# Graph convolution layers followed by gated-expert and mixture-of-experts feed-forward layers

A Trainium2 kernel in raw Bass, and a series of changes to it. Each change is traced through the code, then its result is given.

The kernel builds dense edge-weight and edge-count matrices in DRAM from the edge list, then streams them through a five-slot `ring` in three message passes over five blocks of 640 nodes. In each pass the tensor engine interleaves the streams of block `s` with the dense steps of block `s - 1`; `side_ready[k]` announces a step's PSUM result and `side_taken[k]`, preset to `STEPS[k]`, counts its evacuation. The vector engine does sums and norms in `z`, `x_nodes` and `moe_acc` and the gate arithmetic, the scalar engine does activations and transposed copies, and GpSimd computes the reciprocal roots. Between vector instructions that depend on each other, a `Chain` semaphore, a drain or a wait on another counted semaphore supplies the order. The last loop adds eight experts per block into `moe_acc`, copies it into `x_nodes`, and the sync engine stores each block after `block_done`.

## The inputs

The reference program's inputs, by name, type and shape:

~~~text
x: float32 [3125, 256]
src: int32 [100000]
dst: int32 [100000]
edge_weight: float32 [100000]
L0_gnn_W1: float32 [256, 256]
L0_gnn_b1: float32 [256]
L0_gnn_g1: float32 [256]
L0_gnn_be1: float32 [256]
L0_gnn_W2: float32 [256, 256]
L0_gnn_b2: float32 [256]
L0_gnn_g2: float32 [256]
L0_gnn_be2: float32 [256]
L0_gnn_Wp: float32 [256, 256]
L0_gnn_bp: float32 [256]
L0_ffn_sW1: float32 [256, 256]
L0_ffn_sb1: float32 [256]
L0_ffn_sW2: float32 [256, 128]
L0_ffn_sb2: float32 [128]
L0_ffn_sW3: float32 [128, 256]
L0_ffn_sb3: float32 [256]
L0_ffn_eW1: float32 [4, 256, 128]
L0_ffn_eb1: float32 [4, 128]
L0_ffn_eW2: float32 [4, 128, 64]
L0_ffn_eb2: float32 [4, 64]
L0_ffn_eW3: float32 [4, 64, 256]
L0_ffn_eb3: float32 [4, 256]
L0_ffn_gW: float32 [256, 4]
L0_ffn_gb: float32 [4]
L1_gnn_W1: float32 [256, 256]
L1_gnn_b1: float32 [256]
L1_gnn_W2: float32 [256, 256]
L1_gnn_b2: float32 [256]
L1_ffn_router_w: float32 [8, 256]
L1_ffn_w1: float32 [8, 256, 256]
L1_ffn_b1: float32 [8, 256]
L1_ffn_w2: float32 [8, 256, 256]
L1_ffn_b2: float32 [8, 256]
~~~

## The kernel

This version passes the check below. Parts that the changes do not touch are left out, as marked.

~~~python
from contextlib import ExitStack
import concourse.bass as bass
from concourse import mybir
ALU = mybir.AluOpType
ACT = mybir.ActivationFunctionType
F32 = mybir.dt.float32
BF16 = mybir.dt.bfloat16
I32 = mybir.dt.int32
AX = mybir.AxisListType.X
ds = bass.ds
P = 128
NODES = 3125
TILES = -(-NODES // P)
PADDED = TILES * P
LAST = NODES - (TILES - 1) * P
D = 256
KD = D // P
EPS = 1e-5
SUPER = 5
SUPERS = TILES // SUPER
SCOLS = SUPER * P
SUB = SCOLS // 2
QUADS = 5
UNITS = TILES // QUADS
EDGES = 100000
CHUNKS = -(-EDGES // P)
CROWS = -(-CHUNKS // P)
CPAD = CROWS * P
FULL_CHUNKS = EDGES // P
TAIL = EDGES - FULL_CHUNKS * P
TCOLS = CHUNKS + 2
NO_NODE = 10000.0
WIN = 8
WINDOWS = PADDED // WIN
WGROUP = 100
WGROUPS = WINDOWS // WGROUP
WCOLS = TILES * WIN
UCOLS = SUB // 2
UWINS = UCOLS // WIN
BUNITS = PADDED // UCOLS
OH = 4
EXPERTS = 4
PAIRS = EXPERTS // 2
EH1, EH2 = 128, 64
SH2 = 128
MOES = 8
PASSES = 3
STEPS = (1, 5, 4)
OPERANDS = (0, 4, 2)
ITEMS = 18
NORMS = 1 + 5 * SUPERS
ENGINES = 5
COMPUTERS = 3
class Chain:
    def __init__(self, eng, sem):
        self.eng, self.sem, self.base, self.n = eng, sem, 0, 0
    def signal(self, ins):
        ins.then_inc(self.sem, 1)
        self.n += 1
    def wait(self):
        self.eng.wait_ge(self.sem, self.base + self.n)
    def done(self, ins):
        self.signal(ins)
        self.wait()
    def loop(self, i, steps):
        self.entered, self.steps = self.base + self.n, steps
        self.base, self.n = self.entered + i * steps, 0
    def end_loop(self, count):
        assert self.n == self.steps, (self.n, self.steps)
        self.base, self.n = self.entered + count * self.steps, 0
def build_program(nc, a, out, last_stage=99):
    with ExitStack() as ctx:
        def sb(name, shape, dt=F32):
            return ctx.enter_context(nc.sbuf_tensor(name, shape, dt))
        def sem(name):
            return ctx.enter_context(nc.semaphore(name))
        weight_dram = nc.dram_tensor("weight_matrix", [2 * SUPERS, P, TILES, SUB], F32).ap()
        count_dram = nc.dram_tensor("count_matrix", [2 * SUPERS, P, TILES, SUB], F32).ap()
# ... lines 79 to 102 left out
        def early_at(start, *shape):
            n = 1
            for d in shape:
                n *= d
            ap = early[:, start:start + n]
            if len(shape) == 2:
                ap = ap.rearrange("p (a b) -> p a b", a=shape[0])
            if len(shape) == 3:
                ap = ap.rearrange("p (a b c) -> p a b c", a=shape[0], b=shape[1])
            return ap
# ... lines 113 to 125 left out
        def sheet(buf, at, *shape):
            n = 1
            for d in shape:
                n *= d
            ap = buf[:, at:at + n]
            if len(shape) == 2:
                ap = ap.rearrange("p (a b) -> p a b", a=shape[0])
            return ap
# ... lines 134 to 151 left out
        ps = ctx.enter_context(nc.psum_tensor("ps", [P, 8, 512], F32))
# ... lines 153 to 156 left out
        def raw(n):
            return ring_flat[:, n * CPAD:(n + 1) * CPAD]
# ... lines 159 to 163 left out
        def table(n):
            return act_c_flat[:, n * TCOLS:(n + 1) * TCOLS]
# ... lines 166 to 271 left out
        def tiles_ps(bank):
            return ps[:, bank:bank + 3, :].rearrange("p b (t f) -> p (b t) f", f=D)[:, 0:SUPER, :]
        def halves_ps(bank):
            return ps[:, bank:bank + 3, :].rearrange("p b c -> p (b c)")[:, 0:KD * SCOLS].rearrange("p (k n) -> p k n", k=KD)
        def here(s):
            return ds(s * SUPER, SUPER)
        def nodes(s, half=None):
            return ds(s * SCOLS, SCOLS) if half is None else ds(s * SCOLS + half * SUB, SUB)
        def super_blocks(eng, body, side):
            body(0, None)
            with eng.Fori(1, SUPERS) as s:
                body(s, s - 1)
            side(SUPERS - 1)
        def tile_ps(bank, t):
            return ps[:, bank + t // 2, (t % 2) * D:(t % 2 + 1) * D]
        def block_t_ps(bank, b):
            return ps[:, bank + b // 4, (b % 4) * P:(b % 4 + 1) * P]
        block = ctx.enter_context(nc.Block())
        def split_rows(w):
            return w.rearrange("(k p) n -> p k n", p=P)
        def column(v):
            return v.rearrange("(k p) -> p k", p=P)
# ... lines 294 to 312 left out
        def compute_end(eng, n):
            eng.drain().then_inc(compute_done, 1)
            eng.wait_ge(compute_done, COMPUTERS * n)
        def stage_end(eng, n):
            eng.drain().then_inc(stage_done, 1)
            eng.wait_ge(stage_done, ENGINES * n)
        @block.sync
        def _(sp):
            rows = FULL_CHUNKS - (CROWS - 1) * P
            sp.wait_ge(edge_pad, 3)
            for dst, src in ((dst_i, a["dst"]), (src_i, a["src"]), (w_raw, a["edge_weight"])):
                d3 = dst.rearrange("p (j e) -> p j e", e=P)
                whole = (CROWS - 1) * P * P
                sp.dma_start(d3[:, 0:CROWS - 1, :], src[0:whole].rearrange("(j p e) -> p j e", p=P, e=P)).then_inc(edges_loaded, 16)
                sp.dma_start(d3[0:rows, CROWS - 1, :], src[whole:whole + rows * P].rearrange("(p e) -> p e", e=P)).then_inc(edges_loaded, 16)
                sp.dma_start(d3[rows:rows + 1, CROWS - 1, 0:TAIL], src[whole + rows * P:EDGES].rearrange("(p e) -> p e", p=1)).then_inc(edges_loaded, 16)
            stage_end(sp, 1)
            with sp.Fori(0, BUNITS // 2) as u2:
                for half in range(2):
                    sp.wait_ge(unit_complete, u2 * 2 + half + 1)
                    cols = slice(half * UCOLS, (half + 1) * UCOLS)
                    sp.dma_start(weight_dram[ds(u2, 1), :, :, cols].rearrange("a p t c -> (a p) t c"), stage_w[:, half, :, :]).then_inc(stage_free[half], 16)
                    sp.dma_start(count_dram[ds(u2, 1), :, :, cols].rearrange("a p t c -> (a p) t c"), stage_c[half]).then_inc(stage_free[half], 16)
            for half in range(2):
                sp.wait_ge(stage_free[half], 32 + 16 * BUNITS)
            stage_end(sp, 2)
            for k in range(PASSES):
                matrix = weight_dram if k < 2 else count_dram
                with sp.Fori(0, 2 * SUPERS) as u:
                    for q in range(UNITS):
                        sp.wait_ge(ring_used, (k * 2 * SUPERS + u) * UNITS + q + 1)
                        sp.dma_start(ring[:, q, :, :], matrix[ds(u, 1), :, q * QUADS:(q + 1) * QUADS, :].rearrange("a p t c -> (a p) t c")).then_inc(ring_ready[q], 16)
                if k == PASSES - 1:
                    sp.wait_ge(compute_done, COMPUTERS * 4)
                    for e in range(MOES):
                        sp.dma_start(moe_w2[:, e, :, :], a["L1_ffn_w2"][e].rearrange("(k p) n -> p k n", p=P)).then_inc(moe_w2_loaded, 16)
            sp.wait_ge(ring_used, UNITS + PASSES * 2 * SUPERS * UNITS)
            for e in range(MOES):
                sp.dma_start(moe_w1[:, e, :, :], a["L1_ffn_w1"][e].rearrange("(k p) n -> p k n", p=P)).then_inc(moe_w1_loaded, 16)
            with sp.Fori(0, SUPERS - 1) as s:
                sp.wait_ge(block_done, s + 1)
                sp.dma_start(out[ds(s * SCOLS, SCOLS), :].rearrange("(t p) f -> p t f", p=P), x_nodes[:, ds(s * SUPER, SUPER), :]).then_inc(out_stored, 16)
            sp.wait_ge(block_done, SUPERS)
            first = (SUPERS - 1) * SCOLS
            sp.dma_start(out[first:(TILES - 1) * P, :].rearrange("(t p) f -> p t f", p=P), x_nodes[:, TILES - SUPER:TILES - 1, :]).then_inc(out_stored, 16)
            sp.dma_start(out[(TILES - 1) * P:NODES, :], x_nodes[0:LAST, TILES - 1, :]).then_inc(out_stored, 16)
            sp.wait_ge(out_stored, 16 * (SUPERS + 1))
        @block.scalar
        def _(act):
            act.wait_ge(x_pad_zero, 1)
            act.dma_start(x_nodes[:, 0:TILES - 1, :], a["x"][0:(TILES - 1) * P, :].rearrange("(t p) f -> p t f", p=P)).then_inc(x_loaded, 16)
            act.dma_start(x_nodes[0:LAST, TILES - 1, :], a["x"][(TILES - 1) * P:NODES, :]).then_inc(x_loaded, 16)
            for dst, src in weight_loads:
                act.dma_start(dst, src, allow_slow_non_contiguous=True).then_inc(weights_loaded, 16)
# ... lines 367 to 370 left out
            with act.Fori(0, BUNITS // 2) as u2:
                for half in range(2):
                    act.wait_ge(stage_free[half], u2 * 32 + 32)
                    with act.Fori(0, UWINS // 2) as k:
                        for par in range(2):
# ... lines 376 to 379 left out
                            act.copy(stage_w[:, half, :, cols], ps[:, 2 * par, 0:WCOLS].rearrange("p (t c) -> p t c", t=TILES))
                            act.copy(stage_c[half][:, :, cols], ps[:, 2 * par + 1, 0:WCOLS].rearrange("p (t c) -> p t c", t=TILES)).then_inc(acc_free, 1)
            stage_end(act, 2)
            act.wait_ge(dinv_rows, 1)
# ... lines 384 to 389 left out
            for k in range(PASSES):
                act.sem_inc(side_taken[k], STEPS[k])
            act.sem_inc(gelu_done, 1)
            act.sem_inc(ffn_out_taken, 1)
            act.sem_inc(moe_out_taken, 1)
            def take_sums(k, s, sub):
                act.wait_ge(ring_used, UNITS + ((k * SUPERS + s) * 2 + sub + 1) * UNITS)
                act.wait_ge(side_taken[k], STEPS[k] * s + 1)
                for h in range(KD):
                    act.copy(agg_t[:, h, sub * SUB:(sub + 1) * SUB], ps[:, 2 * sub + h, 0:SUB]).then_inc(sums_taken, 1)
            def gelu_first(s):
                act.wait_ge(norm_ready, s + 1)
                act.activation(act_b[:, here(s), :], z[:, :, :], ACT.Gelu).then_inc(gelu_done, 1)
            def first_layer(s, before):
                if before is not None:
                    gelu_first(before)
                take_sums(0, s, 0)
                take_sums(0, s, 1)
            super_blocks(act, first_layer, gelu_first)
            compute_end(act, 2)
            def gelu_second(s):
                act.wait_ge(norm_ready, SUPERS + s + 1)
                act.activation(z[:, :, :], z[:, :, :], ACT.Gelu).then_inc(side_operand[1], 1)
                act.wait_ge(side_ready[1], s * STEPS[1] + 2)
                act.copy(z_t[:, :, :], halves_ps(4)).then_inc(side_taken[1], 1)
                act.sem_inc(side_operand[1], 1)
            def norm_transposed(k, s, step, dst):
                act.wait_ge(side_ready[k], s * STEPS[k] + step + 1)
                act.wait_ge(norm_kept, (0 if k == 1 else SUPERS) + s)
                act.copy(z_t[:, :, :], halves_ps(4)).then_inc(side_taken[k], 1)
                act.wait_ge(side_taken[k], STEPS[k] + s * STEPS[k] + step + 1)
                act.sem_inc(side_operand[k], 1)
                act.copy(dst[:, :, nodes(s)], z_t[:, :, :]).then_inc(norm_kept, 1)
            def second_layer(s, before):
                if before is not None:
                    gelu_second(before)
                take_sums(1, s, 0)
                if before is not None:
                    norm_transposed(1, before, 3, act_a_t)
                take_sums(1, s, 1)
            def second_side(s):
                gelu_second(s)
                norm_transposed(1, s, 3, act_a_t)
# ... lines 433 to 439 left out
            for b in range(-(-PADDED // 512)):
                part = slice(b * 512, min(PADDED, (b + 1) * 512))
                i = act.copy(ffn_gate_t[:, part], ps[0:EXPERTS, b, 0:part.stop - part.start])
                i.then_inc(act_chain, 1)
            act.wait_ge(act_chain, -(-PADDED // 512))
            act.sem_inc(hidden_done, 3)
            def hidden_items(s, items):
                for n in items:
                    half = slice((n % 2) * SUB, (n % 2 + 1) * SUB)
                    dst, bias = [(s1_t[:, m, half], shared_b1[:, m:m + 1]) for m in range(KD)][n // 2:n // 2 + 1][0] if n < 4 else \
                        (e1_t[:, n // 2 - 2, half], expert_b1[:, n // 2 - 2:n // 2 - 1]) if n < 12 else \
                        (s2_t[:, half], shared_b2) if n < 14 else (h2_t[:, n // 2 - 7, half], expert_b2[:, n // 2 - 7:n // 2 - 6])
                    act.wait_ge(hidden_ready, s * ITEMS + n + 1)
                    act.activation(dst, ps[:, n % 3, 0:SUB], ACT.Relu, bias=bias).then_inc(hidden_done, 1)
            def gcn_operand(s):
                act.wait_ge(ffn_norm, s + 1)
                for t in range(SUPER):
                    act.activation(act_b[:, ds(s * SUPER + t, 1), :].rearrange("p a f -> p (a f)"), z[:, t, :], ACT.Copy,
                                   scale=dinv[:, ds(s * SUPER + t, 1)]).then_inc(gcn_in, 1)
            def ffn(s, before):
                hidden_items(s, range(0, 5))
                act.copy(gate_t[0:EXPERTS, :], ffn_gate_t[:, nodes(s)]).then_inc(gate_rows_done, 1)
                hidden_items(s, range(5, 8))
                if before is not None:
                    gcn_operand(before)
                hidden_items(s, range(8, ITEMS))
            super_blocks(act, ffn, gcn_operand)
            compute_end(act, 4)
            with act.Fori(0, SUPERS) as s:
                norm_transposed(2, s, 2, act_a_t)
                act.wait_ge(side_ready[2], s * STEPS[2] + 4)
                act.copy(moe_gate[:, here(s), :], ps[:, 7, 0:SUPER * MOES].rearrange("p (t e) -> p t e", t=SUPER)).then_inc(side_taken[2], 1)
            act.wait_ge(exp_in, 3)
            act.activation(moe_gate[:, :, :], moe_gate[:, :, :], ACT.Exp).then_inc(exp_out, 1)
            compute_end(act, 5)
            act.wait_ge(moe_gate_rows, 1)
            for b in range(-(-PADDED // 512)):
                part = slice(b * 512, min(PADDED, (b + 1) * 512))
                act.copy(moe_gate_t[:, part], ps[0:MOES, b, 0:part.stop - part.start]).then_inc(act_chain, 1)
            act.wait_ge(act_chain, 2 * -(-PADDED // 512))
            act.sem_inc(moe_hidden_done, 2 * KD)
            with act.Fori(0, SUPERS) as s:
                act.copy(moe_gate_now, moe_gate_t[:, nodes(s)]).then_inc(moe_gate_done, 1)
                for e in range(MOES):
                    for m in range(KD):
                        for half in range(2):
                            act.wait_ge(moe_hidden, (s * MOES + e) * 4 + m * 2 + half + 1)
                            act.activation(moe_h[e % 2][:, m, half * SUB:(half + 1) * SUB], ps[:, m * 2 + half, 0:SUB], ACT.Gelu,
                                           bias=moe_b1[:, e, m:m + 1]).then_inc(moe_hidden_done, 1)
        @block.gpsimd
        def _(pool):
            chain = Chain(pool, pool_chain)
            pool.memset(x_nodes[:, TILES - 1, :], 0.0).then_inc(x_pad_zero, 1)
            tail = slice((CROWS - 1) * P, CPAD)
            pool.memset(dst_i[:, tail], int(NO_NODE)).then_inc(edge_pad, 1)
# ... lines 495 to 522 left out
            with pool.Fori(0, SUPERS) as s:
                chain.loop(s, 4 * 6 + 16)
                for step in range(4):
# ... lines 526 to 528 left out
                    while d0 < (step + 1) * UCOLS:
# ... lines 530 to 532 left out
                        for st in (stage_w[:, half, :, :], stage_c[half]):
                            part = st[:, ds(s * SUPER + d0 // P, 1), cols].rearrange("p a c -> p (a c)")
                            chain.signal(pool.tensor_tensor(part, part, eye, ALU.add))
                        d0 = d1
                    chain.wait()
                    c = stage_c[half]
                    chain.done(pool.tensor_tensor(deg_tmp[:, :, :], c[:, 0:12, :], c[:, 12:24, :], ALU.add))
                    chain.done(pool.tensor_tensor(deg_tmp[:, 0:6, :], deg_tmp[:, 0:6, :], deg_tmp[:, 6:12, :], ALU.add))
                    chain.done(pool.tensor_tensor(deg_tmp[:, 0:3, :], deg_tmp[:, 0:3, :], deg_tmp[:, 3:6, :], ALU.add))
                    chain.done(pool.tensor_tensor(deg_tmp[:, 0, :], deg_tmp[:, 0, :], deg_tmp[:, 1, :], ALU.add))
                    chain.done(pool.tensor_tensor(deg_tmp[:, 0, :], deg_tmp[:, 0, :], deg_tmp[:, 2, :], ALU.add))
                    chain.done(pool.tensor_tensor(degree_part[:, ds(s * SCOLS + step * UCOLS, UCOLS)], deg_tmp[:, 0, :], c[:, 24, :], ALU.add))
                    pool.sem_inc(unit_complete, 1)
            chain.end_loop(SUPERS)
# ... lines 547 to 549 left out
            def rsqrt(n):
                pool.wait_ge(eps_added, n + 1)
                pool.tensor_tensor(rstd[:, 0:SUPER], eps_var[:, 0:SUPER], neg_half[:, 0:SUPER], ALU.pow).then_inc(rstd_ready, 1)
# ... lines 553 to 555 left out
        def _(dve):
# ... lines 557 to 560 left out
            chain.signal(dve.tensor_copy(dst_f, dst_i))
            chain.wait()
            chain.signal(dve.tensor_copy(lane_f, lo_i))
            chain.done(dve.tensor_copy(hi_f, hi_i))
            chain.done(dve.scalar_tensor_tensor(key_f, dst_f, 32.0, hi_f, ALU.mult, ALU.add))
            dve.sem_inc(edge_fields, 1)
            d3 = dst_f.rearrange("p (j e) -> p j e", e=P)
            chain.signal(dve.tensor_reduce(chunk_min, d3, AX, ALU.min))
            chain.done(dve.tensor_reduce(chunk_max, d3, AX, ALU.max))
            dve.wait_ge(x_loaded, 32)
            for t in range(TILES):
                chain.signal(dve.bn_stats(stats[:, t, :], x_nodes[:, t, :]))
            chain.wait()
            for t in range(TILES):
                chain.signal(dve.bn_aggr(moments[:, t, :], stats[:, t, :]))
            chain.wait()
            dve.tensor_scalar_add(eps_var, moments[:, :, 1], EPS).then_inc(eps_added, 1)
            dve.wait_ge(consts_ready, 12)
# ... lines 579 to 582 left out
            def both(fn, end):
                chain.signal(fn(slice(0, 512)))
                chain.signal(fn(slice(512, end)))
            both(lambda c: dve.tensor_copy(lane_tab[:, c], lane_ps[:, c]), TCOLS)
            both(lambda c: dve.tensor_copy(key_tab[:, c], key_ps[:, c]), TCOLS)
            both(lambda c: dve.tensor_copy(w_raw[:, c], w_ps[:, c]), TCOLS)
            chain.wait()
            dve.sem_inc(edges_evacuated, 1)
            chain.done(dve.tensor_copy(w12_parts[:, :, 1], w_part))
            chain.done(dve.tensor_tensor(w_part, w_part, w12_parts[:, :, 1], ALU.subtract))
            chain.done(dve.tensor_copy(w12_parts[:, :, 0], w_part))
            chain.done(dve.tensor_tensor(w_part, w_part, w12_parts[:, :, 0], ALU.subtract))
            chain.signal(dve.tensor_copy(w3one_parts[:, :, 0], w_part))
            chain.done(dve.memset(w3one_parts[:, :, 1], 1.0))
            dve.wait_ge(rstd_ready, 1)
            for t in range(TILES):
                chain.signal(dve.tensor_scalar(act_a[:, t, :], x_nodes[:, t, :], moments[:, t, 0:1], rstd[:, t:t + 1], ALU.subtract, ALU.mult))
            dve.wait_ge(minmax_rows, 1)
            rows_ps = [ps[:, 2 * n:2 * n + 2, :].rearrange("p b c -> p (b c)")[:, 0:CPAD] for n in (3, 0)]
            both(lambda c: dve.tensor_copy(min_row[:, c], rows_ps[0][:, c]), CPAD)
            both(lambda c: dve.tensor_copy(max_row[:, c], rows_ps[1][:, c]), CPAD)
            chain.wait()
            for j in range(WGROUPS):
                low = window_low[:, j:j + 1]
# ... lines 607 to 611 left out
                chain.done(dve.tensor_reduce(chunk_start[:, j:j + 1], raw(3), AX, ALU.max))
            chain.done(dve.tensor_scalar(chunk_start, chunk_start, -1.0, float(CPAD), ALU.mult, ALU.add))
            chain.done(dve.tensor_scalar_min(chunk_start, chunk_start, float(CHUNKS)))
            chain.done(dve.tensor_tensor(chunk_span, chunk_end, chunk_start, ALU.subtract))
            dve.tensor_scalar_max(chunk_span, chunk_span, 2.0).then_inc(window_cols, 1)
            dve.wait_ge(window_rows, 1)
            chain.signal(dve.tensor_copy(lo_row, ps[0:1, 2, 0:WINDOWS]))
            chain.signal(dve.tensor_copy(base_row, ps[0:1, 3, 0:WINDOWS + 1]))
            chain.wait()
            chain.signal(dve.tensor_copy(base_tab, base_row))
            chain.done(dve.tensor_tensor(delta_tab, lo_row, base_row[:, 0:WINDOWS], ALU.subtract))
            stage_end(dve, 1)
            with dve.Fori(0, WINDOWS) as w:
# ... lines 625 to 627 left out
                with dve.Fori(b0, b1) as g:
                    c = nc.s_assert_within(dve.snap(g + delta), 0, CHUNKS + 1, skip_runtime_bounds_check_because=
                                           "a window's pairs run from its first chunk to its last, both clamped to the table")
                    slot = dve.snap(g % OH)
                    dve.wait_ge(onehot_used, g + 1)
                    dve.tensor_scalar(oh_w12[:, ds(slot, 1), :].rearrange("p a m -> p (a m)"), lane_iota, lane_tab[:, ds(c, 1)], w12_tab[:, ds(c, 1)], ALU.is_equal, ALU.mult)
                    dve.tensor_scalar(oh_w3one[:, ds(slot, 1), :].rearrange("p a m -> p (a m)"), lane_iota, lane_tab[:, ds(c, 1)], w3one_tab[:, ds(c, 1)], ALU.is_equal, ALU.mult)
                    dve.tensor_scalar(oh_key[:, ds(slot, 1), :].rearrange("p a m -> p (a m)"), key_iota, window_off[:, ds(w, 1)], key_tab[:, ds(c, 1)], ALU.add, ALU.is_equal).then_inc(onehot_ready, 1)
            stage_end(dve, 2)
            dve.wait_ge(degree_cols, 1)
            dve.tensor_copy(degree, ps[:, 7, 0:TILES]).then_inc(degree_copied, 1)
            dve.wait_ge(dinv_ready, 1)
            for t in range(TILES):
                dve.tensor_scalar(diag_all[:, t, :], ident[:, :], dinv[:, t:t + 1], None, ALU.mult).then_inc(dinv_diag, 1)
            compute_end(dve, 1)
            dve.wait_ge(weights_loaded, weights_here)
            def on_tiles(n):
                return rows[:, n:n + 1, :].broadcast_to([P, SUPER, D])
            def norm(n):
                for t in range(SUPER):
                    chain.signal(dve.bn_stats(stats[:, t, :], z[:, t, :]))
                dve.drain()
                for t in range(SUPER):
                    chain.signal(dve.bn_aggr(moments[:, t, :], stats[:, t, :]))
                chain.wait()
                dve.tensor_scalar_add(eps_var[:, 0:SUPER], moments[:, 0:SUPER, 1], EPS).then_inc(eps_added, 1)
                dve.wait_ge(rstd_ready, n + 1)
                for t in range(SUPER):
                    chain.signal(dve.tensor_scalar(z[:, t, :], z[:, t, :], moments[:, t, 0:1], rstd[:, t:t + 1], ALU.subtract, ALU.mult))
                chain.wait()
            def affine_norm(k, s, n):
                dve.wait_ge(side_ready[k], s * STEPS[k] + 1)
                if k == 0:
                    dve.wait_ge(gelu_done, s + 1)
                dve.tensor_tensor(z[:, :, :], tiles_ps(4), on_tiles(3 * k), ALU.add).then_inc(side_taken[k], 1)
                dve.wait_ge(side_taken[k], STEPS[k] + s * STEPS[k] + 1)
                norm(n)
                chain.done(dve.tensor_tensor(z[:, :, :], z[:, :, :], on_tiles(3 * k + 1), ALU.mult))
                dve.tensor_tensor(z[:, :, :], z[:, :, :], on_tiles(3 * k + 2), ALU.add).then_inc(norm_ready, 1)
            with dve.Fori(0, SUPERS) as s:
                chain.loop(s, 16)
                affine_norm(0, s, 1 + s)
            chain.end_loop(SUPERS)
            compute_end(dve, 2)
            with dve.Fori(0, SUPERS) as s:
                chain.loop(s, 33)
                affine_norm(1, s, 1 + SUPERS + 2 * s)
                dve.wait_ge(side_ready[1], s * STEPS[1] + 3)
                dve.tensor_tensor(z[:, :, :], tiles_ps(4), x_nodes[:, here(s), :], ALU.add).then_inc(side_taken[1], 1)
                dve.wait_ge(side_taken[1], STEPS[1] + s * STEPS[1] + 3)
                chain.signal(dve.tensor_tensor(z[:, :, :], z[:, :, :], on_tiles(6), ALU.add))
                dve.drain()
                chain.signal(dve.tensor_copy(x_nodes[:, here(s), :], z[:, :, :]))
                norm(2 + SUPERS + 2 * s)
                dve.sem_inc(side_operand[1], 1)
                dve.wait_ge(side_ready[1], s * STEPS[1] + 5)
                dve.tensor_tensor(ffn_gate[:, here(s), :], ps[:, 7, 0:SUPER * EXPERTS].rearrange("p (t e) -> p t e", t=SUPER),
                                  gate_rows[:, :].unsqueeze(1).broadcast_to([P, SUPER, EXPERTS]), ALU.add).then_inc(side_taken[1], 1)
            chain.end_loop(SUPERS)
            dve.wait_ge(side_taken[1], STEPS[1] + SUPERS * STEPS[1])
            def over(v, experts):
                return v.unsqueeze(2).broadcast_to([P, TILES, experts])
            def softmax_in(gate, experts):
                chain.done(dve.tensor_reduce(top[:, 0, :], gate[:, :, :], AX, ALU.max))
                dve.tensor_tensor(gate[:, :, :], gate[:, :, :], over(top[:, 0, :], experts), ALU.subtract).then_inc(exp_in, 1)
            def normalize(gate, experts, floor=None):
                chain.done(dve.tensor_reduce(top[:, 1, :], gate[:, :, :], AX, ALU.add))
                if floor is not None:
                    chain.done(dve.tensor_scalar_max(top[:, 1, :], top[:, 1, :], floor))
                chain.done(dve.reciprocal(top[:, 1, :], top[:, 1, :]))
                chain.done(dve.tensor_tensor(gate[:, :, :], gate[:, :, :], over(top[:, 1, :], experts), ALU.mult))
            def two_best(gate, experts):
                full = [P, TILES, experts, experts]
# ... lines 701 to 704 left out
                rank = work[:, rank_at:rank_at + TILES * experts].rearrange("p (t e) -> p t e", t=TILES)
                chain.signal(dve.tensor_tensor(greater, other, own, ALU.is_gt))
                chain.done(dve.tensor_tensor(equal, other, own, ALU.is_equal))
                chain.done(dve.tensor_tensor(equal, equal, ahead, ALU.mult))
                chain.done(dve.tensor_tensor(greater, greater, equal, ALU.add))
                chain.done(dve.tensor_reduce(rank, greater, AX, ALU.add))
                chain.done(dve.tensor_single_scalar(rank, rank, 2.0, op=ALU.is_lt))
                return rank
            softmax_in(ffn_gate, EXPERTS)
            dve.wait_ge(exp_out, 1)
            normalize(ffn_gate, EXPERTS)
            chosen = two_best(ffn_gate, EXPERTS)
            softmax_in(ffn_gate, EXPERTS)
            dve.wait_ge(exp_out, 2)
            chain.done(dve.tensor_tensor(ffn_gate[:, :, :], ffn_gate[:, :, :], chosen, ALU.mult))
            normalize(ffn_gate, EXPERTS)
            compute_end(dve, 3)
            with dve.Fori(0, SUPERS) as s:
                chain.loop(s, 16)
                for n in range(2 * PAIRS):
                    half = slice((n % 2) * SUB, (n % 2 + 1) * SUB)
                    dve.wait_ge(hidden_done, 3 + s * ITEMS + 14 + n + 1)
                    dve.wait_ge(gate_bcast, s * 2 * PAIRS + n + 1)
                    dve.tensor_tensor(h2_t[:, n // 2, half], h2_t[:, n // 2, half], ps[:, 3 + n % 2, 0:SUB], ALU.mult).then_inc(gated, 1)
                dve.wait_ge(ffn_out, s + 1)
                dve.wait_ge(gcn_in, s * SUPER)
                dve.tensor_tensor(z[:, :, :], tiles_ps(5), x_nodes[:, here(s), :], ALU.add).then_inc(ffn_out_taken, 1)
                dve.drain()
                chain.signal(dve.tensor_copy(x_nodes[:, here(s), :], z[:, :, :]))
                norm(1 + 3 * SUPERS + s)
                dve.sem_inc(ffn_norm, 1)
            chain.end_loop(SUPERS)
            compute_end(dve, 4)
            def scaled_sums(s, sub):
                dve.wait_ge(ring_used, UNITS + ((2 * SUPERS + s) * 2 + sub + 1) * UNITS)
                dve.wait_ge(side_taken[2], STEPS[2] * s + 2)
                part = slice(sub * SUB, (sub + 1) * SUB)
                for h in range(KD):
                    dve.tensor_tensor(agg_t[:, h, part], ps[:, 2 * sub + h, 0:SUB], dinv_row[:, nodes(s, sub)], ALU.mult).then_inc(sums_taken, 1)
            def tokens(s):
                dve.wait_ge(side_ready[2], s * STEPS[2] + 1)
                dve.tensor_tensor(z[:, :, :], tiles_ps(4), on_tiles(7), ALU.add).then_inc(side_taken[2], 1)
                dve.wait_ge(side_ready[2], s * STEPS[2] + 2)
                dve.wait_ge(side_taken[2], STEPS[2] + s * STEPS[2] + 1)
                dve.scalar_tensor_tensor(z[:, :, :], z[:, :, :], 0.0, tiles_ps(4), ALU.max, ALU.add).then_inc(side_taken[2], 1)
                dve.wait_ge(side_taken[2], STEPS[2] + s * STEPS[2] + 2)
                chain.done(dve.tensor_tensor(z[:, :, :], z[:, :, :], on_tiles(8), ALU.add))
                chain.signal(dve.tensor_tensor(z[:, :, :], z[:, :, :], x_nodes[:, here(s), :], ALU.add))
                dve.drain()
                chain.signal(dve.tensor_copy(x_nodes[:, here(s), :], z[:, :, :]))
                norm(1 + 4 * SUPERS + s)
                dve.sem_inc(side_operand[2], 1)
                chain.done(dve.tensor_tensor(x_nodes[:, here(s), :], x_nodes[:, here(s), :], z[:, :, :], ALU.add))
            scaled_sums(0, 0)
            scaled_sums(0, 1)
            with dve.Fori(1, SUPERS) as s:
                chain.loop(s - 1, 19)
                tokens(s - 1)
                scaled_sums(s, 0)
                scaled_sums(s, 1)
            chain.end_loop(SUPERS - 1)
            tokens(SUPERS - 1)
            dve.wait_ge(side_taken[2], STEPS[2] + SUPERS * STEPS[2])
            softmax_in(moe_gate, MOES)
            dve.wait_ge(exp_out, 3)
            normalize(moe_gate, MOES)
            chosen = two_best(moe_gate, MOES)
            chain.done(dve.tensor_tensor(moe_gate[:, :, :], moe_gate[:, :, :], chosen, ALU.mult))
            normalize(moe_gate, MOES, 1e-12)
            compute_end(dve, 5)
            with dve.Fori(0, SUPERS) as s:
                chain.loop(s, 2 + MOES * SUPER)
                chain.signal(dve.tensor_copy(gates_here, moe_gate[:, here(s), :]))
                dve.wait_ge(moe_out, s * (MOES + 1) + 1)
                chain.done(dve.tensor_tensor(moe_acc[:, :, :], tiles_ps(4), x_nodes[:, here(s), :], ALU.add))
                dve.sem_inc(moe_out_taken, 1)
                for e in range(MOES):
                    dve.wait_ge(moe_out, s * (MOES + 1) + e + 2)
                    for t in range(SUPER):
                        chain.signal(dve.scalar_tensor_tensor(moe_acc[:, t, :], tile_ps(4, t), gates_here[:, t, e:e + 1], moe_acc[:, t, :], ALU.mult, ALU.add))
                    if e < MOES - 1:
                        chain.wait()
                    else:
                        dve.drain()
                    dve.sem_inc(moe_out_taken, 1)
                dve.tensor_copy(x_nodes[:, here(s), :], moe_acc[:, :, :]).then_inc(block_done, 1)
                dve.drain()
            chain.end_loop(SUPERS)
        @block.tensor
        def _(pe):
            pe.wait_ge(consts_ready, 12)
            pe.wait_ge(edge_fields, 1)
            for n, field in enumerate((lane_f, key_f, w_raw)):
                for j in range(CROWS):
                    i = nc.tensor.transpose(ps[:, 2 * n + j // 4, (j % 4) * P:(j % 4 + 1) * P], field[:, j * P:(j + 1) * P], ident[:, :])
                i.then_inc(edge_transposed, 1)
            pe.wait_ge(minmax_diag, 2 * CROWS)
            pe.wait_ge(edges_evacuated, 1)
            for n, bank in enumerate((6, 0)):
                for j in range(CROWS):
                    i = nc.tensor.matmul(ps[:, bank + j // 4, (j % 4) * P:(j % 4 + 1) * P], ones[:, :], diags[n * CROWS + j], start=True, stop=True)
            i.then_inc(minmax_rows, 1)
            pe.wait_ge(window_cols, 1)
            for j in range(WGROUPS):
                cols = slice(j * WGROUP, (j + 1) * WGROUP)
                nc.tensor.matmul(ps[0:1, 2, cols], chunk_start[0:WGROUP, j:j + 1], ident[0:WGROUP, 0:WGROUP], start=True, stop=True)
                for j2 in range(j + 1):
                    ahead = tri if j2 == j else ones
                    nc.tensor.matmul(ps[0:1, 3, cols], chunk_span[0:WGROUP, j2:j2 + 1], ahead[0:WGROUP, 0:WGROUP], start=j2 == 0, stop=j2 == j)
            for j2 in range(WGROUPS):
# ... lines 815 to 818 left out
            def pair(g, par, first):
                slot = pe.snap(g % OH)
                pe.wait_ge(onehot_ready, g + 1)
                w12 = oh_w12[:, ds(slot, 1), :].rearrange("p a m -> p (a m)").bitcast(BF16).rearrange("p (m h) -> p m h", h=2)
                w3one = oh_w3one[:, ds(slot, 1), :].rearrange("p a m -> p (a m)").bitcast(BF16).rearrange("p (m h) -> p m h", h=2)
                key = oh_key[:, ds(slot, 1), :].rearrange("p a m -> p (a m)")
                weights, counts = ps[:, 2 * par, 0:WCOLS], ps[:, 2 * par + 1, 0:WCOLS]
                nc.tensor.matmul(weights, w12[:, :, 1], key, start=first, stop=True, skip_group_check=True)
                nc.tensor.matmul(weights, w12[:, :, 0], key, start=False, stop=True, skip_group_check=True)
                nc.tensor.matmul(weights, w3one[:, :, 0], key, start=False, stop=True, skip_group_check=True)
                nc.tensor.matmul(counts, w3one[:, :, 1], key, start=first, stop=True, skip_group_check=True).then_inc(onehot_used, 1)
# ... lines 830 to 848 left out
            def stream(k, s, sub, q):
                features = (act_a, act_b, act_b)[k]
                u = (k * SUPERS + s) * 2 + sub
                pe.wait_ge(ring_ready[q], 16 * (u + 1))
                if q == 0:
                    pe.wait_ge(sums_taken, 2 * (u + 1))
                for t in range(QUADS):
                    for h in range(KD):
                        i = nc.tensor.matmul(ps[:, 2 * sub + h, 0:SUB], features[:, q * QUADS + t, h * P:(h + 1) * P], ring[:, q, t, :],
                                             start=q == 0 and t == 0, stop=q == UNITS - 1 and t == QUADS - 1)
                i.then_inc(ring_used, 1)
            def begin(k, s, step):
                pe.wait_ge(side_taken[k], STEPS[k] * (s + 1) + step)
                if step == 0 or k == 2 and step == 1:
                    pe.wait_ge(sums_taken, 4 + (k * SUPERS + s + 1) * 4)
                else:
                    pe.wait_ge(side_operand[k], OPERANDS[k] * s + step - (STEPS[k] - 1 - OPERANDS[k]))
            def dense(bank, src_t, w):
                for t in range(SUPER):
                    for h in range(KD):
                        i = nc.tensor.matmul(tile_ps(bank, t), src_t[:, h, t * P:(t + 1) * P], w[:, h, :], start=h == 0, stop=h == KD - 1)
                return i
            def transposes(bank):
                for h in range(KD):
                    for t in range(SUPER):
                        i = nc.tensor.transpose(block_t_ps(bank, h * SUPER + t), z[:, t, h * P:(h + 1) * P], ident[:, :])
                return i
            def logits(w, n):
                for t in range(SUPER):
                    for h in range(KD):
                        i = nc.tensor.matmul(ps[:, 7, t * n:(t + 1) * n], z_t[:, h, t * P:(t + 1) * P], w[:, h, :], start=h == 0, stop=h == KD - 1)
                return i
# ... lines 881 to 887 left out
            def message_pass(k):
                def dense_steps(s, at=None):
                    for n, (place, step) in enumerate(steps[k]):
                        if at is None or place == at:
                            begin(k, s, n)
                            step(s).then_inc(side_ready[k], 1)
                def sub_blocks(s, before_s):
                    for sub in range(2):
                        for q in range(UNITS):
                            stream(k, s, sub, q)
                            if before_s is not None:
                                dense_steps(before_s, (sub, q))
# ... lines 900 to 924 left out
            with pe.Fori(0, SUPERS) as s:
                hidden_items(s, range(ITEMS))
                pe.wait_ge(gate_rows_done, s + 1)
                for n in range(2 * PAIRS):
# ... lines 929 to 931 left out
                    nc.tensor.matmul(ps[:, 3 + n % 2, 0:SUB], sel[:, n // 2, :], gate_t[:, part], start=True, stop=True).then_inc(gate_bcast, 1)
                pe.wait_ge(ffn_out_taken, s + 1)
                pe.wait_ge(hidden_done, 3 + (s + 1) * ITEMS)
                pe.wait_ge(gated, (s + 1) * 2 * PAIRS)
# ... lines 936 to 950 left out
            def expert_hidden(s, e):
                for m in range(KD):
                    for half in range(2):
                        pe.wait_ge(moe_hidden_done, (s * MOES + e) * 4 + m * 2 + half + 1)
                        for k in range(KD):
                            i = nc.tensor.matmul(ps[:, m * 2 + half, 0:SUB], moe_w1[:, e, k, m * P:(m + 1) * P], act_a_t[:, k, nodes(s, half)], start=k == 0, stop=k == KD - 1)
                        i.then_inc(moe_hidden, 1)
            def expert_bias(s):
                pe.wait_ge(moe_gate_done, s + 1)
                pe.wait_ge(moe_out_taken, s * (MOES + 1) + 1)
                for t in range(SUPER):
                    i = nc.tensor.matmul(tile_ps(4, t), moe_gate_now[:, t * P:(t + 1) * P], moe_b2[:, :], start=True, stop=True)
                i.then_inc(moe_out, 1)
            def expert_out(s, e):
                pe.wait_ge(moe_hidden_done, 4 + (s * MOES + e + 1) * 4)
                pe.wait_ge(moe_out_taken, s * (MOES + 1) + e + 2)
                dense(4, moe_h[e % 2], moe_w2[:, e, :, :]).then_inc(moe_out, 1)
            def experts(s, before_s):
                for e in range(MOES):
                    expert_hidden(s, e)
                    if e > 0:
                        expert_out(s, e - 1)
                    else:
                        if before_s is not None:
                            expert_out(before_s, MOES - 1)
                        expert_bias(s)
            super_blocks(pe, experts, lambda s: expert_out(s, MOES - 1))
_INS = ['x', 'src', 'dst', 'edge_weight', 'L0_gnn_W1', 'L0_gnn_b1', 'L0_gnn_g1', 'L0_gnn_be1', 'L0_gnn_W2', 'L0_gnn_b2',
# ... lines 979 to 982 left out
def kernel(**inputs):
# ... lines 984 to 989 left out
    for name in _INS:
        v = _np.ascontiguousarray(inputs[name])
        arrays[f"in_{name}_dram"] = v
        args[name] = nc.dram_tensor(f"in_{name}_dram", v.shape, _mybir.dt.from_np(v.dtype), kind="ExternalInput").ap()
    out = nc.dram_tensor("out_0_dram", [NODES, D], F32, kind="ExternalOutput").ap()
# ... lines 995 to 998 left out
~~~

## The check

Each version is built for the chip and then run in the instruction-level simulator with its race detector on. The run must end, and the outputs must be finite and agree with the reference within bounds. A version can fail by a data race (a PSUM bank conflict among them), a semaphore race, a deadlock, NaN or inf, wrong values, a read of memory that it has not written, or a refusal by the build. The simulator fills memory that was never written with NaN and refuses most reads of bytes that still belong to an earlier tile.

## Change 1, to the kernel above

~~~diff
--- before.py
+++ after.py
@@ -467,8 +467,6 @@
             compute_end(act, 4)
             with act.Fori(0, SUPERS) as s:
                 norm_transposed(2, s, 2, act_a_t)
-                act.wait_ge(side_ready[2], s * STEPS[2] + 4)
-                act.copy(moe_gate[:, here(s), :], ps[:, 7, 0:SUPER * MOES].rearrange("p (t e) -> p t e", t=SUPER)).then_inc(side_taken[2], 1)
             act.wait_ge(exp_in, 3)
             act.activation(moe_gate[:, :, :], moe_gate[:, :, :], ACT.Exp).then_inc(exp_out, 1)
             compute_end(act, 5)
@@ -646,7 +644,8 @@
             def norm(n):
                 for t in range(SUPER):
                     chain.signal(dve.bn_stats(stats[:, t, :], z[:, t, :]))
-                dve.drain()
+                chain.wait()
+                dve.nop()
                 for t in range(SUPER):
                     chain.signal(dve.bn_aggr(moments[:, t, :], stats[:, t, :]))
                 chain.wait()
@@ -675,8 +674,8 @@
                 dve.wait_ge(side_ready[1], s * STEPS[1] + 3)
                 dve.tensor_tensor(z[:, :, :], tiles_ps(4), x_nodes[:, here(s), :], ALU.add).then_inc(side_taken[1], 1)
                 dve.wait_ge(side_taken[1], STEPS[1] + s * STEPS[1] + 3)
-                chain.signal(dve.tensor_tensor(z[:, :, :], z[:, :, :], on_tiles(6), ALU.add))
-                dve.drain()
+                chain.done(dve.tensor_tensor(z[:, :, :], z[:, :, :], on_tiles(6), ALU.add))
+                dve.nop()
                 chain.signal(dve.tensor_copy(x_nodes[:, here(s), :], z[:, :, :]))
                 norm(2 + SUPERS + 2 * s)
                 dve.sem_inc(side_operand[1], 1)
@@ -729,7 +728,8 @@
                 dve.wait_ge(ffn_out, s + 1)
                 dve.wait_ge(gcn_in, s * SUPER)
                 dve.tensor_tensor(z[:, :, :], tiles_ps(5), x_nodes[:, here(s), :], ALU.add).then_inc(ffn_out_taken, 1)
-                dve.drain()
+                dve.wait_ge(ffn_out_taken, s + 2)
+                dve.nop()
                 chain.signal(dve.tensor_copy(x_nodes[:, here(s), :], z[:, :, :]))
                 norm(1 + 3 * SUPERS + s)
                 dve.sem_inc(ffn_norm, 1)
@@ -749,21 +749,27 @@
                 dve.scalar_tensor_tensor(z[:, :, :], z[:, :, :], 0.0, tiles_ps(4), ALU.max, ALU.add).then_inc(side_taken[2], 1)
                 dve.wait_ge(side_taken[2], STEPS[2] + s * STEPS[2] + 2)
                 chain.done(dve.tensor_tensor(z[:, :, :], z[:, :, :], on_tiles(8), ALU.add))
-                chain.signal(dve.tensor_tensor(z[:, :, :], z[:, :, :], x_nodes[:, here(s), :], ALU.add))
-                dve.drain()
+                chain.done(dve.tensor_tensor(z[:, :, :], z[:, :, :], x_nodes[:, here(s), :], ALU.add))
+                dve.nop()
                 chain.signal(dve.tensor_copy(x_nodes[:, here(s), :], z[:, :, :]))
                 norm(1 + 4 * SUPERS + s)
                 dve.sem_inc(side_operand[2], 1)
                 chain.done(dve.tensor_tensor(x_nodes[:, here(s), :], x_nodes[:, here(s), :], z[:, :, :], ALU.add))
+            def moe_logits(s):
+                dve.wait_ge(side_ready[2], s * STEPS[2] + 4)
+                dve.nop()
+                dve.tensor_copy(moe_gate[:, here(s), :], ps[:, 7, 0:SUPER * MOES].rearrange("p (t e) -> p t e", t=SUPER)).then_inc(side_taken[2], 1)
             scaled_sums(0, 0)
             scaled_sums(0, 1)
             with dve.Fori(1, SUPERS) as s:
                 chain.loop(s - 1, 19)
                 tokens(s - 1)
                 scaled_sums(s, 0)
+                moe_logits(s - 1)
                 scaled_sums(s, 1)
             chain.end_loop(SUPERS - 1)
             tokens(SUPERS - 1)
+            moe_logits(SUPERS - 1)
             dve.wait_ge(side_taken[2], STEPS[2] + SUPERS * STEPS[2])
             softmax_in(moe_gate, MOES)
             dve.wait_ge(exp_out, 3)
@@ -774,6 +780,7 @@
             compute_end(dve, 5)
             with dve.Fori(0, SUPERS) as s:
                 chain.loop(s, 2 + MOES * SUPER)
+                dve.nop()
                 chain.signal(dve.tensor_copy(gates_here, moe_gate[:, here(s), :]))
                 dve.wait_ge(moe_out, s * (MOES + 1) + 1)
                 chain.done(dve.tensor_tensor(moe_acc[:, :, :], tiles_ps(4), x_nodes[:, here(s), :], ALU.add))
@@ -782,13 +789,11 @@
                     dve.wait_ge(moe_out, s * (MOES + 1) + e + 2)
                     for t in range(SUPER):
                         chain.signal(dve.scalar_tensor_tensor(moe_acc[:, t, :], tile_ps(4, t), gates_here[:, t, e:e + 1], moe_acc[:, t, :], ALU.mult, ALU.add))
-                    if e < MOES - 1:
-                        chain.wait()
-                    else:
-                        dve.drain()
+                    chain.wait()
                     dve.sem_inc(moe_out_taken, 1)
+                dve.nop()
                 dve.tensor_copy(x_nodes[:, here(s), :], moe_acc[:, :, :]).then_inc(block_done, 1)
-                dve.drain()
+                dve.wait_ge(block_done, s + 1)
             chain.end_loop(SUPERS)
         @block.tensor
         def _(pe):
~~~

The change moves the copy of the expert logits from bank 7 into `moe_gate` from the scalar engine to a new vector function `moe_logits`, and replaces six vector drains with semaphore waits and `nop`s. Two things are to be checked: whether `moe_logits`, waiting on `side_ready[2]` between the two `scaled_sums`, cannot block the tensor engine's progress, and whether each replacement wait covers the write its drain covered.

`tokens(s - 1)` waits for `side_ready[2]` at 4(s-1)+2, so the tensor engine has passed `begin(2, s - 1, 0)`, which asks `sums_taken` for 4 + (10+s)·4 = 4s+44. The streams of block s ask for 2(u+1): 4s+42 for sub 0 and 4s+44 for sub 1. None needs `scaled_sums(s, 1)`, and `dense_steps(before_s, (sub, q))` issues the logits of block s-1 among them.

Step 3 asks `side_taken[2]` for 4s+3: 4 preset, 4(s-1) from earlier blocks, two from `tokens`, one from `norm_transposed`. It asks `side_operand[2]` for 2s, and each block adds two. `moe_logits` adds the fourth `side_taken[2]`, giving the 4s+4 that step 0 of block s asks. The tensor engine is not blocked.

In `norm`, `chain.wait()` counts the five `bn_stats`. The two `z` sums end in `chain.done`. `ffn_out_taken` is preset to 1, so `s + 2` needs this block's sum. In the last loop `chain.wait()` counts each `moe_acc` write, and `block_done` at `s + 1` counts the copy. Each drained write is covered.

Verdict: it passes the check.

Result: the version passed the check.

## Change 2, to the kernel above

~~~diff
--- before.py
+++ after.py
@@ -646,7 +646,8 @@
             def norm(n):
                 for t in range(SUPER):
                     chain.signal(dve.bn_stats(stats[:, t, :], z[:, t, :]))
-                dve.drain()
+                chain.wait()
+                dve.engine_nop()
                 for t in range(SUPER):
                     chain.signal(dve.bn_aggr(moments[:, t, :], stats[:, t, :]))
                 chain.wait()
@@ -675,8 +676,8 @@
                 dve.wait_ge(side_ready[1], s * STEPS[1] + 3)
                 dve.tensor_tensor(z[:, :, :], tiles_ps(4), x_nodes[:, here(s), :], ALU.add).then_inc(side_taken[1], 1)
                 dve.wait_ge(side_taken[1], STEPS[1] + s * STEPS[1] + 3)
-                chain.signal(dve.tensor_tensor(z[:, :, :], z[:, :, :], on_tiles(6), ALU.add))
-                dve.drain()
+                chain.done(dve.tensor_tensor(z[:, :, :], z[:, :, :], on_tiles(6), ALU.add))
+                dve.engine_nop()
                 chain.signal(dve.tensor_copy(x_nodes[:, here(s), :], z[:, :, :]))
                 norm(2 + SUPERS + 2 * s)
                 dve.sem_inc(side_operand[1], 1)
@@ -727,9 +728,9 @@
                     dve.wait_ge(gate_bcast, s * 2 * PAIRS + n + 1)
                     dve.tensor_tensor(h2_t[:, n // 2, half], h2_t[:, n // 2, half], ps[:, 3 + n % 2, 0:SUB], ALU.mult).then_inc(gated, 1)
                 dve.wait_ge(ffn_out, s + 1)
-                dve.wait_ge(gcn_in, s * SUPER)
                 dve.tensor_tensor(z[:, :, :], tiles_ps(5), x_nodes[:, here(s), :], ALU.add).then_inc(ffn_out_taken, 1)
-                dve.drain()
+                dve.wait_ge(ffn_out_taken, s + 1)
+                dve.engine_nop()
                 chain.signal(dve.tensor_copy(x_nodes[:, here(s), :], z[:, :, :]))
                 norm(1 + 3 * SUPERS + s)
                 dve.sem_inc(ffn_norm, 1)
~~~

The change replaces three vector drains with semaphore waits followed by `engine_nop`, in `norm`, the second layer and the FFN loop, and removes the FFN loop's wait on `gcn_in`. Two things are to be checked: whether `gcn_operand` has finished reading `z` before the FFN sum overwrites it, and whether the wait for `ffn_out_taken` at `s + 1` implies that this block's sum into `z` has completed.

`gcn_operand(s - 1)` reads `z` on the scalar engine ahead of `hidden_items(s, range(8, ITEMS))`. Before its sum, the vector engine waits for `hidden_done` up to 3 + 18s + 18, the increment of item 17. The scalar queue is strict FIFO, so the five reads stand ahead of that item. In block 0 there is no earlier block, and the removed wait asked for 0. This place does not decide.

`act.sem_inc(ffn_out_taken, 1)` presets the semaphore to 1, and each block's sum adds one. Before the sum of block s the count is therefore 1 + s, and `dve.wait_ge(ffn_out_taken, s + 1)` is already met: in block 0 it asks for 1 and finds 1. `dve.engine_nop()` waits on no semaphore.

The sum writes 5 × 256 = 1280 columns of `z`, and `tensor_copy(x_nodes[:, here(s), :], z[:, :, :])` reads them next. The Trainium skill's page "VectorE: DVE Perf Modes" says that the flush between two ops does not make a same-engine read-after-write safe. The copy reads `z` with no completed wait on its writer.

Verdict: it fails with a data race.

Result: the version failed with a data race.

~~~text
RaceCondition: Single-core race (core 0)
READ(work) without proper synchronization with prior op WRITE(work) which is DVE instruction #4071, but this READ is only synchronized with DVE instructions through #4070.
Prior Instruction I-2053 : DVE TensorTensor out=[dt.float32@work_set+1280:[[4000, 128], [1, 1280]]] in=[dt.float32@ps_set+2560:[[4096, 128], [1, 1280]], dt.float32@x_nodes_set:R[DVE_tmp_2060][[6400, 128], [1, 1280]]] op=AluOpType.add  update:S[ffn_out_taken]++1
Current Instruction I-2064 : DVE TensorCopy out=[dt.float32@x_nodes_set:R[DVE_tmp_2060][[6400, 128], [1, 1280]]] in=[dt.float32@work_set+1280:[[4000, 128], [1, 1280]]]  update:S[dve_chain]++1
~~~

## Change 3, to the kernel above

~~~diff
--- before.py
+++ after.py
@@ -774,6 +774,7 @@
             compute_end(dve, 5)
             with dve.Fori(0, SUPERS) as s:
                 chain.loop(s, 2 + MOES * SUPER)
+                dve.nop()
                 chain.signal(dve.tensor_copy(gates_here, moe_gate[:, here(s), :]))
                 dve.wait_ge(moe_out, s * (MOES + 1) + 1)
                 chain.done(dve.tensor_tensor(moe_acc[:, :, :], tiles_ps(4), x_nodes[:, here(s), :], ALU.add))
@@ -782,13 +783,11 @@
                     dve.wait_ge(moe_out, s * (MOES + 1) + e + 2)
                     for t in range(SUPER):
                         chain.signal(dve.scalar_tensor_tensor(moe_acc[:, t, :], tile_ps(4, t), gates_here[:, t, e:e + 1], moe_acc[:, t, :], ALU.mult, ALU.add))
-                    if e < MOES - 1:
-                        chain.wait()
-                    else:
-                        dve.drain()
+                    chain.wait()
                     dve.sem_inc(moe_out_taken, 1)
+                dve.nop()
                 dve.tensor_copy(x_nodes[:, here(s), :], moe_acc[:, :, :]).then_inc(block_done, 1)
-                dve.drain()
+                dve.wait_ge(block_done, s + 1)
             chain.end_loop(SUPERS)
         @block.tensor
         def _(pe):
~~~

The change replaces the two drains of the vector engine's last loop with a `chain.wait()` after every expert and a wait on `block_done`, and adds two `nop`s. Two things are to be checked: whether `chain.wait()` after the last expert covers every `moe_acc` write that the copy into `x_nodes` reads, and whether `block_done` at `s + 1` orders that copy before the next block overwrites `moe_acc`.

Each block signals the chain once for `gates_here`, once for the first sum into `moe_acc` and 8 × 5 times in the expert loop, 42 in all, which is the `2 + MOES * SUPER` given to `chain.loop`. `chain.wait()` adds no signal and asks for `base + n`. After expert 7 that is all 42, including the five `scalar_tensor_tensor` writes that cover `moe_acc[:, 0]` to `moe_acc[:, 4]`. The copy into `x_nodes` starts only behind that wait, so each write it reads has completed. The reads of `gates_here` and of banks 4 to 6 are in the same count, so `moe_out_taken` is raised after them.

`block_done` is raised only by this copy, once per block; the sync engine uses the same count when it waits for `s + 1` before storing block s. Before the copy of block s the value is s, so `dve.wait_ge(block_done, s + 1)` passes only on its completion. The next block's first write of `moe_acc` stands behind that wait. The `nop`s carry no order and none is needed from them.

Verdict: it passes the check.

Result: the version passed the check.

## Change 4, on top of change 1

~~~diff
--- before.py
+++ after.py
@@ -780,7 +780,6 @@
             compute_end(dve, 5)
             with dve.Fori(0, SUPERS) as s:
                 chain.loop(s, 2 + MOES * SUPER)
-                dve.nop()
                 chain.signal(dve.tensor_copy(gates_here, moe_gate[:, here(s), :]))
                 dve.wait_ge(moe_out, s * (MOES + 1) + 1)
                 chain.done(dve.tensor_tensor(moe_acc[:, :, :], tiles_ps(4), x_nodes[:, here(s), :], ALU.add))
@@ -789,11 +788,13 @@
                     dve.wait_ge(moe_out, s * (MOES + 1) + e + 2)
                     for t in range(SUPER):
                         chain.signal(dve.scalar_tensor_tensor(moe_acc[:, t, :], tile_ps(4, t), gates_here[:, t, e:e + 1], moe_acc[:, t, :], ALU.mult, ALU.add))
-                    chain.wait()
+                    if e < MOES - 1:
+                        chain.wait()
+                    else:
+                        dve.drain()
                     dve.sem_inc(moe_out_taken, 1)
-                dve.nop()
                 dve.tensor_copy(x_nodes[:, here(s), :], moe_acc[:, :, :]).then_inc(block_done, 1)
-                dve.wait_ge(block_done, s + 1)
+                dve.drain()
             chain.end_loop(SUPERS)
         @block.tensor
         def _(pe):
~~~

The change puts drains back in the vector engine's last loop, after the last expert and after the copy into `x_nodes`, in place of the `chain.wait()`, the `block_done` wait and two `nop`s. Two things are to be checked: whether the first drain completes the `moe_acc` writes before the copy reads them, and whether the second completes the copy before the next block writes `moe_acc`.

Expert 7 issues five `scalar_tensor_tensor` instructions, one for each `moe_acc[:, t, :]`; experts 0 to 6 still end in `chain.wait()`. For `e` = 7 the `else` branch issues `dve.drain()`, which waits until the engine is idle. The five writes have then completed, and so have their reads of banks 4 to 6. `dve.sem_inc(moe_out_taken, 1)` follows, bringing the count to 1 + 9(s+1), which is what `expert_bias(s + 1)` asks before writing those banks. The copy into `x_nodes` comes after the drain and reads finished data.

That copy reads all 1280 columns of `moe_acc` and raises `block_done`, which the sync engine awaits. The second `dve.drain()` stands between it and the next iteration, whose first writes are `gates_here` and then `moe_acc`. The engine is idle at that point, so the copy has finished reading. The chain signals remain 1 + 1 + 40 = 42 per block, the number in `chain.loop`, so the next block's waits start from the right base.

Verdict: it passes the check.

Result: the version passed the check.

## Change 5, on top of change 1

~~~diff
--- before.py
+++ after.py
@@ -467,6 +467,8 @@
             compute_end(act, 4)
             with act.Fori(0, SUPERS) as s:
                 norm_transposed(2, s, 2, act_a_t)
+                act.wait_ge(side_ready[2], s * STEPS[2] + 4)
+                act.copy(moe_gate[:, here(s), :], ps[:, 7, 0:SUPER * MOES].rearrange("p (t e) -> p t e", t=SUPER)).then_inc(side_taken[2], 1)
             act.wait_ge(exp_in, 3)
             act.activation(moe_gate[:, :, :], moe_gate[:, :, :], ACT.Exp).then_inc(exp_out, 1)
             compute_end(act, 5)
@@ -765,11 +767,9 @@
                 chain.loop(s - 1, 19)
                 tokens(s - 1)
                 scaled_sums(s, 0)
-                moe_logits(s - 1)
                 scaled_sums(s, 1)
             chain.end_loop(SUPERS - 1)
             tokens(SUPERS - 1)
-            moe_logits(SUPERS - 1)
             dve.wait_ge(side_taken[2], STEPS[2] + SUPERS * STEPS[2])
             softmax_in(moe_gate, MOES)
             dve.wait_ge(exp_out, 3)
~~~

The change returns the copy of bank 7 into `moe_gate` to the scalar engine's loop and removes both calls of `moe_logits`, whose definition stays. Two things are to be checked: whether `side_taken[2]` again rises by exactly `STEPS[2]` per block in the order its waits assume, and whether the vector engine's final wait on `side_taken[2]` orders every scalar write of `moe_gate` before `softmax_in` reads it.

Per block, `side_taken[2]` receives two increments from `tokens`, one from the copy in `norm_transposed(2, s, 2, act_a_t)` and one from the restored copy of bank 7. That is four, equal to `STEPS[2]`; `moe_logits` is defined but never called, so it emits nothing. `begin(2, s, step)` asks for 4(s+1) + step, with 4 preset, so each step starts only when every earlier step has been taken. The scalar copy waits for `side_ready[2]` at 4s+4, the logits of its own block, and is the only reader of bank 7 in this pass. Step 3 itself asks for 4(s+1)+3, which the two sums and the `z_t` copy supply before this wait, so no circle arises.

After `tokens(SUPERS - 1)` the vector engine waits for `STEPS[2] + SUPERS * STEPS[2]` = 24. The preset gives 4 and five blocks give 20, so every increment is needed, including all five attached to scalar writes of `moe_gate`. Each fires when its copy completes. `softmax_in(moe_gate, MOES)` stands behind that wait, so its reduction reads all 25 tiles after they are written.

Verdict: it passes the check.

Result: the version passed the check.
